# A change to a kernel

A Trainium2 kernel in raw Bass. Each change is traced through the code before it is run; then its result is given, and at the end why.

## The inputs

From the reference program:

~~~python
kernel_name = 'mk_conv_attn_hybrid_d4_conv_nchw128_r4_6cc230'
~~~

The reference program's inputs, by name, type and shape:

~~~text
x: float32 [32, 32, 16, 16]
L0_conv_g: float32 [32]
L0_conv_w_qkv: float32 [384, 32]
L0_conv_mem_kv: float32 [2, 4, 32, 4]
L0_conv_w_out: float32 [32, 128]
L0_conv_b_out: float32 [32]
L1_conv_weight_comp: float32 [32, 169]
L1_conv_kpe: float32 [1, 1, 51, 51]
L2_attn_v_matrix: float32 [4, 8, 1, 32, 32]
L2_attn_q_matrix: float32 [4, 8, 1, 32, 32]
L2_ffn_router_w: float32 [32, 8]
L2_ffn_router_b: float32 [8]
L2_ffn_expert_w: float32 [8, 32, 32]
L2_ffn_expert_b: float32 [8, 32]
L3_attn_Wq: float32 [32, 32]
L3_attn_bq: float32 [32]
L3_attn_Wk: float32 [32, 32]
L3_attn_bk: float32 [32]
L3_attn_Wv: float32 [32, 32]
L3_attn_bv: float32 [32]
L3_attn_Wu: float32 [32, 64]
L3_attn_bu: float32 [64]
L3_attn_pos_w: float32 [1023]
L3_attn_ln_gamma: float32 [64]
L3_attn_ln_beta: float32 [64]
L3_attn_Wf: float32 [64, 32]
L3_attn_bf: float32 [32]
L3_ffn_ffn_w1: float32 [33, 19, 32, 128]
L3_ffn_ffn_b1: float32 [33, 19, 128]
L3_ffn_ffn_w2: float32 [33, 19, 128, 32]
L3_ffn_ffn_b2: float32 [33, 19, 32]
L3_ffn_wq: float32 [33, 19, 32, 32]
L3_ffn_wk: float32 [33, 19, 32, 32]
L3_ffn_wv: float32 [33, 19, 32, 32]
L3_ffn_wo: float32 [33, 19, 32, 32]
L3_ffn_attn_mask: bool [33, 19]
L3_ffn_ffn_mask: bool [33, 19]
~~~

## The kernel

This version passes the check below. Parts that the changes do not touch are left out, as marked.

~~~python
import concourse.bass as bass
import numpy as np
from concourse import mybir
from contextlib import ExitStack
F32 = mybir.dt.float32
BF16 = mybir.dt.bfloat16
I32 = mybir.dt.int32
ALU = mybir.AluOpType
ACT = mybir.ActivationFunctionType
AXX = mybir.AxisListType.X
B, C, H, W = 32, 32, 16, 16
N = H * W
J, G = 4, 8
S = N // 128
COLS = G * N
CH = 512
NCH = COLS // CH
# ... lines 18 to 38 left out
        mm = pe.matmul(m.ps[32 * q:32 * q + 32, bank, 0:NQ], m.gather[:, g, :],
                       sq[:, g * N + q * NQ:g * N + (q + 1) * NQ], start=first, stop=final)
# ... lines 41 to 47 left out
    for bank, g0, g1 in SPREAD_SETS:
# ... lines 49 to 55 left out
    bank, g0, g1 = SPREAD_SETS[k // BANKS_FREE]
    at = (2 * k - g0) * NQ
# ... lines 58 to 60 left out
def keep_busy(pe, m, bank, n, what=None):
# ... lines 62 to 64 left out
def token_norm(m, sem, name, parts, outs, eps, mean_w, gamma=None, ready=None):
# ... lines 66 to 75 left out
    ps = m.ps
# ... lines 77 to 86 left out
        for half in range(2):
# ... lines 88 to 94 left out
        for half in range(2):
# ... lines 96 to 101 left out
    def run_dve(dve, first=None):
# ... lines 103 to 108 left out
        for half in range(2):
            dve.wait_ge(std_ready, half + 1)
            dve.reciprocal(m.rstd[:, half * NQ:(half + 1) * NQ],
# ... lines 112 to 144 left out
def linear_attention(nc, m, sem, d):
    ps = m.ps
# ... lines 147 to 199 left out
    def rows_of(j):
        return slice(32 * j, 32 * j + 32)
# ... lines 202 to 223 left out
    with nc.Block() as block:
        @block.tensor
        def _(pe):
# ... lines 227 to 238 left out
            def key_maxima(w):
# ... lines 240 to 242 left out
                pe.matmul(ps[:, j, :], m.wqkv[rows_of(j), 128:256], xn[rows_of(j), g * N:(g + 2) * N],
                          start=True, stop=True).then_inc(kproj_ready, 1)
            def value_round(r):
                if r:
                    pe.wait_ge(v_copied, RND * r)
                for i in range(RND):
                    for j in range(J):
                        mm = pe.matmul(ps[:, 4 + j, i * 128:(i + 1) * 128], xn[rows_of(j), tokens(RND * r + i)],
                                       m.wvo[rows_of(j), :], start=True, stop=True)
                mm.then_inc(v_ready, 1)
            def key_round(r):
                if r:
                    pe.wait_ge(kexp_done, 2 * r)
                for i in range(RND):
                    u = RND * r + i
                    for j in range(J):
                        o = ps[:, 4 + j, i * 128:(i + 1) * 128]
                        pe.matmul(o, m.lsel[rows_of(j), u // S, :], m.kmrow[rows_of(j), :], start=True, stop=False)
                    for j in range(J):
                        o = ps[:, 4 + j, i * 128:(i + 1) * 128]
                        mm = pe.matmul(o, xn[rows_of(j), tokens(u)], m.wqkv[rows_of(j), 128:256],
                                       start=False, stop=True)
                mm.then_inc(k_ready, 1)
            def query_round(r):
                if r:
                    pe.wait_ge(qsub_done, RND * r)
                for i in range(RND):
                    for j in range(J):
                        mm = pe.matmul(ps[:, j, i * 128:(i + 1) * 128], xn[rows_of(j), tokens(RND * r + i)],
                                       m.wqkv[rows_of(j), 0:128], start=True, stop=True)
# ... lines 273 to 282 left out
            def context(first, end):
                for bank, b0, b1 in W2_BANKS:
                    for b in range(max(first, b0), min(end, b1)):
                        g, j = divmod(b, J)
                        for s in range(S):
                            u = S * g + s
                            for h in range(HEADS):
                                mm = pe.matmul(ps[rows_of(h), bank, (b - b0) * 33:(b - b0 + 1) * 33],
                                               ek[:, u, j, rows_of(h)], m.vtok1[u][:, j, h, :],
# ... lines 292 to 319 left out
            for h in range(HEADS):
                mm = pe.matmul(ps[rows_of(h), 6, 0:33], m.kemt[:, rows_of(h)], m.memvo[:, h, :],
# ... lines 322 to 346 left out
            for k in range(NCH):
                wait_copied(pe, 4 * k + 2)
                wait_copied(pe, 4 * k + 3)
                for h in range(2):
                    for j in range(J):
                        g = 2 * k + h
                        mm = pe.matmul(ps[rows_of(j), k, h * N:(h + 1) * N], m.w2[:, g * J + j, :],
# ... lines 354 to 356 left out
        def _(dve):
# ... lines 358 to 375 left out
            dve.reciprocal(m.rstd[:, 0:NQ], m.rstd[:, NQ:2 * NQ]).then_inc(inv_ready, 1)
            dve.wait_ge(m.lasting_loaded, 16 * 2)
            dve.tensor_tensor(m.wobd[:, :].rearrange("p (h c) -> p h c", h=HEADS),
                              m.wo[:, None, :].broadcast_to([128, HEADS, C]),
                              m.blkone[:, 0:128:C].unsqueeze(2).broadcast_to([128, HEADS, C]),
# ... lines 381 to 400 left out
            def subtract_maxima(u):
                dve.tensor_reduce(by_head(q_stat(m.qmax, u)), q_bank(u), AXX, ALU.max).then_inc(qmax_ready, 1)
                dve.wait_ge(qmax_ready, u + 1)
                dve.tensor_tensor(q_unit(u), q_bank(u),
                                  by_head(q_stat(m.qmax, u)).unsqueeze(3).broadcast_to([128, J, HEADS, DH]),
                                  ALU.subtract).then_inc(qsub_done, 1)
            def invert_sums(u):
# ... lines 408 to 410 left out
                dve.reciprocal(q_stat(m.qinv, u), q_stat(m.qsum, u)).then_inc(qinv_ready, 1)
# ... lines 412 to 442 left out
            dve.reciprocal(m.ksum[:, :].unsqueeze(2), m.w2sum[:, :, C:C + 1]).then_inc(kinv_ready, 1)
# ... lines 444 to 446 left out
            dve.tensor_tensor(m.w2[:, :, :], m.w2sum[:, :, 0:C],
                              m.ksum[:, :, None].broadcast_to([128, B, C]), ALU.mult).then_inc(w2_scaled, 1)
# ... lines 449 to 456 left out
        def _(act):
# ... lines 458 to 465 left out
            def copy_values(u):
                i = u % RND
                act.activation(m.vtok1[u][:, :, :, 0:C],
                               ps[:, 4:8, i * 128:(i + 1) * 128].rearrange("p j (h c) -> p j h c", h=HEADS),
                               ACT.Copy).then_inc(v_copied, 1)
# ... lines 471 to 477 left out
            def copy_queries(u):
                act.wait_ge(qt_ready, u + 1)
                act.activation(qf_unit(u), turned_queries(u), ACT.Copy).then_inc(qt_copied, 1)
# ... lines 481 to 530 left out
        def _(pool):
# ... lines 532 to 541 left out
            for q, (lo, hi) in enumerate(CLASS_SPANS):
                n = hi - lo + 1
                pool.tensor_copy(m.wclass[:, :, R - hi:R - lo + 1],
                                 wc[:, CLASS0:CLASS0 + CLASSES, CLASS0 + q:CLASS0 + q + 1]
                                 .broadcast_to([C, CLASSES, n])).then_inc(classes, 1)
# ... lines 547 to 560 left out
            for half in range(2):
                g = slice(half * G // 2, (half + 1) * G // 2)
                pool.tensor_tensor(m.kmem[:, half * B // 2:(half + 1) * B // 2, :].rearrange("p (g j) c -> p g j c", j=J),
                                   m.kfac[:, :].rearrange("p (j g) -> p g j", j=J)[:, g, :].unsqueeze(3)
                                   .broadcast_to([128, G // 2, J, 33]),
                                   m.w2mem[:, None, None, :].broadcast_to([128, G // 2, J, 33]),
                                   ALU.mult).then_inc(memterm, 1)
            for u in range(UN):
                pool.wait_ge(qinv_ready, u + 1)
                pool.tensor_tensor(q_unit(u), q_unit(u), by_head(q_stat(m.qinv, u)).unsqueeze(3)
                                   .broadcast_to([128, J, HEADS, DH]), ALU.mult).then_inc(qnorm_done, 1)
def peripheral_convolution(nc, m, sem, d):
    ps = m.ps
# ... lines 574 to 606 left out
        bank = 4 if ci == LAST and s == 1 else (4 + ci) % 8
# ... lines 608 to 610 left out
    with nc.Block() as block:
# ... lines 612 to 684 left out
        def _(act):
            norm.act(act)
            for q in range(NCH):
                act.wait_ge(yt_ready, q + 1)
                act.activation(zt[:, :].rearrange("p (s g x) -> p g s x", s=S, g=G)[:, 2 * q:2 * q + 2],
                               ps[:, q, :].rearrange("p (g s x) -> p g s x", g=2, s=S),
                               ACT.Copy).then_inc(yt_copied, 1)
            for w in made_by[0]:
                act.wait_ge(t_ready, w + 1)
                act.activation(T[:, order[w][0], :], ps[:, w % 4, :], ACT.Copy).then_inc(t_copied_a, 1)
            def copy_out(ci):
                act.wait_ge(out_ready, ci + 1)
                act.activation(m.co[:, ci, :], ps[:, (4 + ci) % 8, 0:N],
                               ACT.Copy).then_inc(out_copied, 1)
            copy_out(0)
            for ci in range(C // 4):
# ... lines 701 to 703 left out
                if ci < LAST:
                    act.activation(token[:, :, :, 4 * ci:4 * ci + 4],
                                   ps[:, (4 + ci) % 8, N:2 * N].rearrange("p (s cc b) -> p s b cc", s=S, cc=4),
                                   ACT.Copy).then_inc(token_copied_a, 1)
                else:
                    act.activation(token_part(ci, 0), by_image(token_half(ci, 0)), ACT.Copy).then_inc(token_copied_a, 1)
        @block.gpsimd
        def _(pool):
            norm.pool(pool)
            for spent in m.spent[0]:
                pool.sem_clear(spent)
        @block.vector
        def _(dve):
# ... lines 717 to 720 left out
            for w in made_by[1]:
# ... lines 722 to 724 left out
                dve.tensor_tensor(T[:, t, :].rearrange("p (c x) -> p c x", c=C),
                                  ps[:, w % 4, :].rearrange("p (c x) -> p c x", c=C),
                                  m.kmat[:, half, None, y * W:(y + 1) * W].broadcast_to([128, C, W]),
# ... lines 728 to 737 left out
def linear_transformer(nc, m, sem):
    ps = m.ps
# ... lines 740 to 770 left out
    def spread(dve, dst, src):
        return dve.tensor_tensor(dst.rearrange("p g (j c) -> p g j c", j=J),
                                 src.unsqueeze(2).broadcast_to([128, GH, J, 32]),
                                 m.blkone[:, :].rearrange("p (j c) -> p j c", j=J).unsqueeze(1)
                                 .broadcast_to([128, GH, J, 32]), ALU.mult)
    norm = token_norm(m, sem, "ln1", [m.x], [m.z], EPS_T, m.blkmean)
    with nc.Block() as block:
# ... lines 778 to 843 left out
        def _(pool):
            for spent in m.spent[1]:
                pool.sem_clear(spent)
        @block.vector
        def _(dve):
            norm.dve(dve)
            for hf in HALVES:
                dve.wait_ge(g_ready[hf], 1)
                dve.tensor_tensor(half(gbd, hf), by_batch(ps[:, 5 + 2 * hf, :]),
                                  m.blkone[:, None, :].broadcast_to([128, GH, 128]), ALU.mult).then_inc(g_masked[hf], 1)
            for L in range(LAYERS):
                for hf in HALVES:
# ... lines 856 to 858 left out
                    dve.scalar_tensor_tensor(half(m.amat, hf), by_batch(bank_mw(hf)), 1.0 / (N * ZHEADS),
                                             m.ident32[:, None, :].broadcast_to([128, GH, 32]),
# ... lines 861 to 878 left out
        def _(act):
            norm.act(act)
            for q in range(NCH):
                act.wait_ge(zt_ready, q + 1)
                act.activation(zt[:, q * CH:(q + 1) * CH], ps[:, q, :], ACT.Copy).then_inc(zt_copied, 1)
            for L in range(LAYERS):
                for q in range(NCH):
                    hf = q // (NCH // 2)
                    act.wait_ge(p_ready[hf], NCH // 2 * L + q % (NCH // 2) + 1)
                    act.activation(m.pmat[:, 2 * q:2 * q + 2, :].rearrange("p g d -> p (g d)"), ps[:, q, :],
                                   ACT.Copy).then_inc(p_copied[hf], 1)
                for hf in HALVES:
                    if L < LAYERS - 1:
                        act.wait_ge(r_ready[hf], L + 1)
                        act.activation(half(m.rmat, hf), by_batch(bank_rg(hf)), ACT.Copy).then_inc(r_copied[hf], 1)
                    act.wait_ge(wt_ready[hf], L + 1)
                    act.activation(half(m.wt, hf), by_batch(bank_mw(hf)), ACT.Copy).then_inc(wt_copied[hf], 1)
def mixture_of_experts(nc, m, sem):
    ps = m.ps
# ... lines 898 to 920 left out
    with nc.Block() as block:
# ... lines 922 to 980 left out
        def _(dve):
# ... lines 982 to 989 left out
            def choose_experts(half):
                l, k, one, sel = (lots(t, half) for t in (m.lg, m.key, m.one1, m.sel2))
                most, place, share, second = (m.stat[:, i, half * HT:(half + 1) * HT] for i in range(4))
                rank = m.rank[:, None, :].broadcast_to(bc)
                def over(t):
                    return t.unsqueeze(2).broadcast_to(bc)
                dve.wait_ge(logits_ready, half + 1)
                step(dve.tensor_tensor(l, ps[:, (0, 5)[half], 0:HT * E].rearrange("p (t e) -> p t e", e=E),
                                       m.rb[:, None, :].broadcast_to(bc), ALU.add))
# ... lines 999 to 1014 left out
                step(dve.reciprocal(share, place))
# ... lines 1016 to 1040 left out
        def _(act):
# ... lines 1042 to 1045 left out
            for half in range(2):
                act.wait_ge(gt_ready, half + 1)
                act.activation(m.gt[:, half * 1024:(half + 1) * 1024], turned_gates(half),
                               ACT.Copy).then_inc(gt_copied, 1)
        @block.gpsimd
        def _(pool):
            pool.memset(m.gparts[:, :, 3, :], 0.0).then_inc(parts_made, 1)
            for spent in m.spent[2]:
                pool.sem_clear(spent)
def squared_attention(nc, m, sem):
    ps = m.ps
    z = m.z
    vm = m.vm
    vtok = m.tmpA
# ... lines 1060 to 1074 left out
    pv_ready = sem("sa_pv_ready")
# ... lines 1076 to 1081 left out
    def rows_of(j):
        return slice(32 * j, 32 * j + 32)
# ... lines 1084 to 1086 left out
    with nc.Block() as block:
        @block.tensor
        def _(pe):
# ... lines 1090 to 1103 left out
            def scores(u0):
# ... lines 1105 to 1112 left out
                for s in range(S):
                    at = g * N + s * 128
                    for u in (u0, u0 + 1):
                        for k in range(2):
                            rows = rows_of(2 * order[u][2] + k)
# ... lines 1118 to 1121 left out
            def position(g):
                pe.wait_ge(v_done, g // 2 + 1)
                for s in range(S):
                    pe.matmul(ps[:, 6 + g % 2, N:2 * N], vtok[:, (2 * g + s) * 128:(2 * g + s + 1) * 128],
                              m.relt[:, s, :], start=(s == 0), stop=(s == S - 1))
            def values(u0):
# ... lines 1128 to 1136 left out
                for s in range(S):
                    at = 0 if s == 0 else N
                    for k in range(2):
                        for u in (u0, u0 + 1):
                            j = 2 * order[u][2] + k
                            mm = pe.matmul(ps[rows_of(j), 6 + g % 2, s * 128:N], vm[:, (2 * g + s) * J + j, h, :],
                                           m.att[:, u % SLOTS, k, at:at + N - s * 128],
                                           start=(h == 0 and s == 0), stop=(h == AH - 1 and s == S - 1))
                            if k == 1 and s == S - 1:
                                mm.then_inc(pv_ready, 1)
# ... lines 1147 to 1152 left out
        def _(dve):
# ... lines 1154 to 1159 left out
            def copy_out(g):
                dve.wait_ge(pv_ready, UG * (g + 1))
# ... lines 1162 to 1166 left out
            for k in range(NCH):
                dve.wait_ge(v_ready, k + 1)
                dve.tensor_tensor(vtok[:, k * CH:(k + 1) * CH].rearrange("p (a d) -> p a d", d=32),
                                  ps[:, NCH + k, :].rearrange("p (a d) -> p a d", d=32),
                                  m.bv[:, None, :].broadcast_to([128, 16, 32]), ALU.add).then_inc(v_biased, 1)
            for u in range(NU):
                dve.wait_ge(scores_ready, u + 1)
                if u >= SLOTS:
                    dve.wait_ge(pv_ready, u - SLOTS + 1)
                dve.tensor_tensor(diagonal(u),
                                  ps[:, 2 * (u % 3):2 * (u % 3) + 2, :]
                                  .rearrange("p k (d n) -> p k d n", n=128)[:, :, 0:3:2, :],
                                  m.causal[:, None, None, :].broadcast_to([128, 2, 2, 128]),
# ... lines 1180 to 1188 left out
        def _(act):
# ... lines 1190 to 1196 left out
            def silu_values(k):
                c = slice(k * CH, (k + 1) * CH)
                act.wait_ge(v_biased, k + 1)
                act.activation(vtok[:, c], vtok[:, c], ACT.Silu).then_inc(v_done, 1)
# ... lines 1201 to 1206 left out
            def spread_values(first, end):
                act.wait_ge(v_done, end)
                t = slice(4 * J * first, 4 * J * end)
                for h in range(AH):
                    c = slice(AHD * h, AHD * (h + 1))
                    act.activation(vm[:, t, h, c], vtok[:, first * CH:end * CH].rearrange("p (t d) -> p t d", d=32)[:, :, c],
                                   ACT.Copy).then_inc(v_spread, 1)
# ... lines 1214 to 1224 left out
                if u == NCH + 2:
                    spread_values(1, NCH)
            silu(NU - 2)
# ... lines 1228 to 1233 stand in the diff
    gamma = [(m.gam[:, i:i + 1], m.bet[:, i:i + 1]) for i in range(2)]
    norm = token_norm(m, sem, "sa_norm", [m.sa, m.pa], [m.sa, m.pa], EPS_A, m.blkmean64, gamma)
    u_ready = sem("sa_u_ready")
# ... lines 1237 to 1240 left out
    both = ((1, m.pa), (0, m.sa))
# ... lines 1242 to 1294 left out
    return n + 3
def routed_blocks(nc, m, sem):
    ps = m.ps
# ... lines 1298 to 1304 stand in the diff
    ut, vtok = m.tmpA, m.tmpB
    go = {e: sem("rb_go_" + e) for e in ("sp", "pe", "act", "pool", "dve")}
    tables = sem("rb_tables")
    zeroed = sem("rb_zeroed")
    ctl = sem("rb_ctl")
    cleared = sem("rb_cleared")
    added = sem("rb_added")
    NLOAD = 3
# ... lines 1313 to 1319 stand in the diff
    RELU_A, RELU_V = (0, 1, 2, 4, 6), (3, 5, 7)
    sets = []
    for p in range(2):
        sets.append({name: sem(f"rb{p}_{name}") for name in NAMES})
    def rows_of(j):
        return slice(32 * j, 32 * j + 32)
    def pair(h):
        return (2, 3) if h == 0 else (0, 1)
    def scored(g, h):
        return 2 * g + h + 1
    def state(eng, name, regs, p):
        eng.wait_ge(go[name], 1)
        eng.reg_load(regs, m.state[0:1, 4 * p:4 * p + 3])
        eng.sem_clear(go[name])
# ... lines 1334 to 1348 left out
    def wait_relu(eng, sg, r):
        if r in RELU_A:
            eng.wait_ge(sg["relu_a"], RELU_A.index(r) + 1)
        else:
            eng.wait_ge(sg["relu_v"], RELU_V.index(r) + 1)
    def registers(eng, name):
        return [eng.alloc_register(f"{name}_{r}") for r in ("step", "op", "code")]
    with nc.Block() as block:
        @block.sync
        def _(sp):
            regs = registers(sp, "sp")
            sp.dma_start(m.atab[:, :], m.d_atab).then_inc(tables, 16)
            def body(p):
# ... lines 1362 to 1366 left out
                with sp.If(sp.snap(regs[2]) > 1):
                    sp.dma_start(m.wsm[p].rearrange("d k (j c) -> d k j c", j=J),
                                 row(m.d_small)[0].rearrange("d (k c) -> d k c", k=4)[:, :, None, :]
                                 .broadcast_to([C, 4, J, C])).then_inc(sg["matrices"], 16)
                with sp.Else():
                    sp.nop()
                sp.dma_start(m.w1[p], row(m.d_w1).broadcast_to([J, C, HID])).then_inc(sg["up_loaded"], 16)
                sp.dma_start(m.b1[:, p:p + 1], row(m.d_b1)[0]).then_inc(sg["loaded"], 16)
                sp.dma_start(m.w2f[p], row(m.d_w2)[0]).then_inc(sg["loaded"], 16)
                sp.dma_start(m.b2[:, p:p + 1], row(m.d_b2).broadcast_to([J, C, 1])).then_inc(sg["loaded"], 16)
# ... lines 1377 to 1385 left out
        def _(pe):
            regs = registers(pe, "pe")
            def body(p, leading=False):
                sg, old = sets[p], sets[1 - p]
                def scores(g, j, half):
                    cols = slice(g * N, (g + 1) * N)
                    at = g * N + half * 128
                    return pe.matmul(ps[:, j, half * N:(half + 1) * N], ut[rows_of(j), at:at + 128], h[rows_of(j), cols],
                                     start=True, stop=True)
                def shift(g, j):
# ... lines 1396 to 1398 left out
                    return pe.matmul(ps[:, turned_bank(g, j), :].rearrange("p (t n) -> p t n", t=S),
                                     m.sel[rows_of(j), g, :], m.mrow[rows_of(j), g % 2, None, :].broadcast_to([32, S, N]),
                                     start=True, stop=False)
                def turned(g, j, t):
                    at = g * N + t * 128
                    mm = pe.matmul(ps[:, turned_bank(g, j), t * N:(t + 1) * N], h[rows_of(j), at:at + 128],
                                   ut[rows_of(j), g * N:(g + 1) * N], start=False, stop=(t == S - 1))
                    if t == S - 1:
                        mm.then_inc(sg["st_ready"], 1)
                def pair_scores(g, h_):
                    for half in range(S):
                        for j in pair(h_):
                            mm = scores(g, j, half)
# ... lines 1412 to 1417 stand in the diff
                    mm.then_inc(sg["m_ready"], 1)
                def pair_turned(g, i):
                    a, b = 2 * i, 2 * i + 1
                    if i == 0:
                        pe.wait_ge(sg["m_copied"], g + 1)
                    shift(g, a)
                    shift(g, b)
# ... lines 1425 to 1432 stand in the diff
                                mm = scores(g + 2, j, t)
                            if t == S - 1:
                                mm.then_inc(sg["s_ready"], 1)
                        turned(g, a, t)
                        turned(g, b, t)
                def values(g):
                    pe.wait_ge(sg["exp_done"], J * (g + 1))
                    if g >= 1:
                        pe.wait_ge(sg["y_kept"], g)
# ... lines 1442 to 1450 stand in the diff
                            mm = pe.matmul(ps[rows_of(j), 6, N:2 * N], m.ones32[:, :], m.esum[:, g % 2, j, :],
                                           start=True, stop=True)
                    else:
                        for t in range(S):
# ... lines 1455 to 1461 stand in the diff
                              start=True, stop=True).then_inc(sg["u_ready"], 1)
                def token_values(q, bank):
# ... lines 1464 to 1468 left out
                def attention():
# ... lines 1470 to 1483 left out
                    pe.sem_inc(old["through"], 1)
                    token_values(0, 4)
                    for i in range(2):
                        pe.wait_ge(sg["max_done"], scored(0, i))
# ... lines 1488 to 1490 left out
                    maxima(0)
                    token_values(1, 5)
                    pe.wait_ge(sg["vt_copied"], 2)
                    for g in range(G):
                        pair_turned(g, 0)
                        if g == 0:
                            token_values(2, 6)
                        elif g == 1:
# ... lines 1499 to 1510 stand in the diff
                    sums(G - 1)
                def feed_forward():
                    pe.wait_ge(sg["up_loaded"], 16)
                    def up(r):
# ... lines 1515 to 1517 left out
                        for i in range(2):
                            j = 2 * half + i
                            mm = pe.matmul(ps[:, 2 * (r % 3) + i, :], m.w1[p][rows_of(j), :],
# ... lines 1521 to 1527 stand in the diff
                        pe.wait_ge(sg["loaded"], 16 * NLOAD)
                        pe.wait_ge(sg["first_relu"], 1)
# ... lines 1530 to 1536 stand in the diff
                    first_token()
                    for k in range(NCH):
                        if k + 1 < NCH:
                            chunk_up(k + 1)
                        if k == 0:
# ... lines 1542 to 1547 stand in the diff
                        wait_relu(pe, sg, 2 * k + 1)
                        for j in range(J):
                            mm = pe.matmul(ps[32 * j:32 * j + 32, 7 - k % 2, :], m.w2f[p], m.z1[:, (J * k + j) % 8, :],
                                           start=True, stop=True)
                        mm.then_inc(sg["z2_ready"], 1)
                    state(pe, "pe", regs, 1 - p)
                def without_attention():
# ... lines 1555 to 1563 stand in the diff
                    state(pe, "pe", regs, 1 - p)
                if leading:
                    with pe.If(pe.snap(regs[2]) > 1):
# ... lines 1567 to 1584 left out
            pe.sem_inc(sets[1]["z2_copied"], NCH)
# ... lines 1586 to 1593 left out
        def _(act):
            regs = registers(act, "act")
            def body(p):
                sg = sets[p]
                def attention():
                    for k, bank in enumerate((4, 5, 7, 6)):
                        act.wait_ge(sg["u_ready"], k + 1)
                        act.activation(ut[:, k * CH:(k + 1) * CH], ps[:, bank, :], ACT.Copy).then_inc(sg["u_copied"], 1)
                    def copy_values(k, bank):
                        act.wait_ge(sg["vt_ready"], k + 1)
                        act.activation(vtok[:, k * CH:(k + 1) * CH], ps[:, bank, :], ACT.Copy).then_inc(sg["vt_copied"], 1)
                    copy_values(0, 4)
                    act.wait_ge(sg["m_ready"], 1)
                    act.activation(m.mrow[:, 0, :], m_ps(0), ACT.Copy).then_inc(sg["m_copied"], 1)
# ... lines 1608 to 1625 stand in the diff
                    act.activation(h[:, k * CH:(k + 1) * CH], ps[:, 7 - k % 2, :], ACT.Identity,
                                   bias=m.b2[:, p:p + 1]).then_inc(sg["z2_copied"], 1)
                def feed_forward():
# ... lines 1629 to 1632 left out
                    def relu(r):
                        act.wait_ge(sg["z1_ready"], r + 1)
                        if r >= 4:
                            act.wait_ge(sg["z2_ready"], (r - 4) // 2 + 1)
                        act.activation(hidden_pair(r), ps[:, up_pair(r), :], ACT.Relu, bias=m.b1[:, p:p + 1])\
                            .then_inc(sg["relu_a"], 1)
# ... lines 1639 to 1656 left out
                act.sem_inc(sg["through"], 1)
            gate.act(act)
            act.activation(m.warm[:, :], m.eps[0:1, 0:1], ACT.Exp)
            act.sem_inc(sets[1]["through"], 1)
            state(act, "act", regs, 0)
            in_turns(act, regs, body)
            act.activation(m.warm[:, :], m.eps[0:1, 0:1], ACT.Copy).then_inc(finished, 1)
        @block.gpsimd
        def _(pool):
# ... lines 1666 to 1668 left out
            def body(p):
                sg, old = sets[p], sets[1 - p]
                def split(g):
                    mx = m.mx[:, g, :].rearrange("p (j s) -> p s j", s=S)
                    part = [m.parts[:, g % 2, :, :, 3 * g + i] for i in range(3)]
                    pool.wait_ge(sg["max_done"], scored(g, 1))
                    if g >= 2:
                        pool.wait_ge(sg["m_ready"], g - 1)
                    pool.tensor_copy(part[0], mx).then_inc(sg["parts"], 1)
                    pool.wait_ge(sg["parts"], 4 * g + 1)
                    pool.tensor_tensor(m.left[:, :, :], mx, part[0], ALU.subtract).then_inc(sg["parts"], 1)
                    pool.wait_ge(sg["parts"], 4 * g + 2)
                    pool.tensor_copy(part[1], m.left[:, :, :]).then_inc(sg["parts"], 1)
# ... lines 1682 to 1705 stand in the diff
                    pool.sem_clear(old[name])
                pool.sem_inc(cleared, 1)
                with pool.If(pool.snap(regs[2]) > 1):
# ... lines 1709 to 1715 left out
        def _(dve):
            regs = registers(dve, "dve")
            def choose(p, again=True, row=None, read=None):
# ... lines 1719 to 1730 left out
                if read is not None:
                    dve.sem_inc(read, 1)
# ... lines 1733 to 1735 left out
                if again:
                    dve.wait_ge(cleared, 1)
                    dve.sem_clear(cleared)
# ... lines 1739 to 1744 left out
                for x in go.values():
                    dve.sem_inc(x, 1)
# ... lines 1747 to 1749 left out
                dve.sem_clear(ctl)
            def candidates():
                next_codes(dve, m, ctl, m.cprod[:, :, :])
                dve.sem_clear(ctl)
            def body(p):
                sg = sets[p]
                def attention():
# ... lines 1757 to 1761 left out
                    def maximum(g, h_):
                        a = pair(h_)[0]
                        dve.wait_ge(sg["s_ready"], scored(g, h_))
                        dve.tensor_reduce(m.mx[:, g, 2 * a:2 * a + 4], ps[:, a:a + 2, :].rearrange("p i (s m) -> p (i s) m", s=S),
                                          AXX, ALU.max).then_inc(sg["max_done"], 1)
# ... lines 1767 to 1793 stand in the diff
                    choose(1 - p, row=ps[0:1, 7, 64:64 + NOPS], read=sg["first_read"])
                    def relu(r):
                        dve.wait_ge(sg["z1_ready"], r + 1)
                        if r >= 4:
                            dve.wait_ge(sg["z2_ready"], (r - 4) // 2 + 1)
                        dve.tensor_scalar(hidden_pair(r), ps[:, up_pair(r), :], m.b1[:, p:p + 1], 0.0, ALU.add,
                                          ALU.max).then_inc(sg["relu_v"], 1)
# ... lines 1801 to 1804 left out
                    attention()
                with dve.Else():
                    candidates()
# ... lines 1808 to 1814 stand in the diff
            def first_choice():
                dve.wait_ge(gate.done, 1)
                choose(0, again=False)
            gate.dve(dve, first_choice)
            dve.sem_inc(sets[1]["through"], 1)
# ... lines 1820 to 1826 left out
def place(nc, m, ctx):
    def sb(name, shape, dt=F32):
        return ctx.enter_context(nc.sbuf_tensor(name, shape, dt))
    m.ps = ctx.enter_context(nc.psum_tensor("ps", [128, 8, CH], F32))
# ... lines 1831 to 1837 left out
    def view(at, names, dims, dt=F32, base=R_):
        size = 1
        for d in dims:
            size *= d
        t = base[:, at:at + (size // 2 if dt == BF16 else size)]
        if dt != F32:
            t = t.bitcast(dt)
        if len(dims) == 1:
            return t
        letters = "abcde"[:len(dims)]
        kw = {letters[i]: dims[i] for i in range(1, len(dims))}
        return t.rearrange(f"p ({' '.join(letters)}) -> p {' '.join(letters)}", **kw)
# ... lines 1850 to 1857 left out
    at = 2064
# ... lines 1859 to 1872 left out
    at = 2 * r
# ... lines 1874 to 1882 left out
    at = 3 * r + COLS + 1024
# ... lines 1884 to 1886 left out
    at = 0
# ... lines 1888 to 1903 left out
    m.et = view(2 * r, "", [2, J, S * N])
    m.yz = view(2 * r + 4096, "", [G, 2 * N])
    m.atab = view(3 * r, "", [512])
    m.sel = view(3 * r, "", [G, 128], BF16)
    m.esum = view(3 * r + 3072, "", [2, J, N])
    m.parts = view(3 * r + 1792, "", [2, S, J, 32], BF16)
# ... lines 1910 to 1915 stand in the diff
        for dims in dims_of:
            out.append(view(at, "", dims, base=t))
# ... lines 1918 to 1960 left out
    at = COLS + 12 * N + 6 * CH + 2 * N
# ... lines 1962 to 1986 left out
def load_first(nc, m, sem, d):
# ... lines 1988 to 1995 left out
    with nc.Block() as block:
# ... lines 1997 to 2025 left out
        def _(dve):
# ... lines 2027 to 2034 left out
            dve.reciprocal(m.inv8[:, :], m.std8[:, :]).then_inc(inv, 1)
# ... lines 2036 to 2039 left out
def second_norm(m, sem, d):
# ... lines 2041 to 2053 left out
    def run_dve(dve):
# ... lines 2055 to 2060 left out
        dve.reciprocal(m.inv8[:, :], m.std8[:, :]).then_inc(inv, 1)
# ... lines 2062 to 2067 left out
    def run_act(act):
        for s, t in enumerate((m.ol, m.orr)):
            act.activation(m.onehot[s][:, :], t[:, :], ACT.Copy).then_inc(cast, 1)
        act.wait_ge(m.loaded_classes, 16 * 16)
        for s in range(2):
            act.activation(m.bparts[s][:, 0, :], rest[s], ACT.Copy).then_inc(cast, 1)
        act.wait_ge(moments, G)
        act.activation(m.std8[:, :], m.bag[:, 1:2 * G:2], ACT.Sqrt, bias=m.eps[:, 0:1]).then_inc(std, 1)
        for s in range(2):
            act.wait_ge(left, s + 1)
            act.activation(m.bparts[s][:, 1, :], rest[s], ACT.Copy).then_inc(cast, 1)
# ... lines 2079 to 2090 left out
def prepare(dve, m, made):
# ... lines 2092 to 2100 left out
    for i in range(3):
        step(dve.tensor_copy(m.ebpart[:, i, :], m.ebrep[:, :]))
        step(dve.tensor_tensor(m.ebrep[:, :], m.ebrep[:, :], m.ebpart[:, i, :], ALU.subtract))
        step(dve.tensor_tensor(m.ebbd[:, i, :].rearrange("p (j c) -> p j c", j=J),
                               m.ebpart[:, i, None, :].broadcast_to([128, J, C]),
                               m.jmask[:, :, None].broadcast_to([128, J, C]), ALU.mult))
    step(dve.tensor_copy(m.sele[:, :, :], m.sele32[:, :, :]))
    step(dve.tensor_copy(m.wt[:, :, :], m.ident32[:, None, :].broadcast_to([128, G, 32])))
# ... lines 2109 to 2119 left out
    step(dve.tensor_tensor(base, m.rs[:, :].unsqueeze(2).broadcast_to(bc), m.ro[:, None, :].broadcast_to(bc), ALU.add))
# ... lines 2121 to 2123 left out
def conv_attn_hybrid(nc, d):
    m = Mem()
    with ExitStack() as ctx:
        place(nc, m, ctx)
# ... lines 2128 to 2131 left out
        m.tables_loaded = ctx.enter_context(nc.semaphore("tables_loaded"))
        m.early_loaded = ctx.enter_context(nc.semaphore("early_loaded"))
        m.lasting_loaded = ctx.enter_context(nc.semaphore("lasting_loaded"))
        m.loaded = ctx.enter_context(nc.semaphore("loaded"))
        m.loaded_classes = ctx.enter_context(nc.semaphore("loaded_classes"))
        m.classes_stored = ctx.enter_context(nc.semaphore("classes_stored"))
        m.loaded_kpe = ctx.enter_context(nc.semaphore("loaded_kpe"))
        sems = []
        def held(stack):
            def sem(name):
                sems.append(stack.enter_context(nc.semaphore(name)))
                return sems[-1]
            return sem
        early = ctx.enter_context(ExitStack())
        sem = held(early)
        load_first(nc, m, sem, d)
        linear_attention(nc, m, sem, d)
        m.spent = [list(sems)]
        sems.clear()
        middle = ctx.enter_context(ExitStack())
        sem = held(middle)
        peripheral_convolution(nc, m, sem, d)
        m.spent.append(list(sems))
        sems.clear()
        late = ctx.enter_context(ExitStack())
# ... lines 2157 to 2168 stand in the diff
    p = np.arange(128)
    f = np.float32
    out = {"ident": np.eye(128, dtype=f),
# ... lines 2172 to 2175 left out
           "rank": np.broadcast_to(np.arange(E, 0, -1), (128, E)).astype(f),
# ... lines 2177 to 2189 left out
    out["headmask"] = np.broadcast_to(np.arange(32)[None, :] // AHD == np.arange(AH)[:, None],
# ... lines 2191 to 2266 left out
~~~

## The check

Each version is built for the chip and then run in the instruction-level simulator with its race detector on. The run must end, and the outputs must be finite and agree with the reference within bounds. A version can fail by a data race, a semaphore race, a deadlock, NaN or inf, wrong values, a read of memory that it has not written, or a refusal by the build. The simulator fills memory that was never written with NaN and refuses most reads of bytes that still belong to an earlier tile.

## Change 1, to the kernel above

~~~diff
--- before.py
+++ after.py
@@ -1228,6 +1228,8 @@
         @block.gpsimd
         def _(pool):
             pool.memset(vm[:, :, :, :], 0.0).then_inc(v_zeroed, 1)
+            for spent in m.spent[3]:
+                pool.sem_clear(spent)
             for u in range(1, NU, 2):
                 pool.wait_ge(causal_done, u + 1)
                 pool.tensor_tensor(diagonal(u), diagonal(u), diagonal(u), ALU.mult).then_inc(diag_squared[1], 1)
@@ -1298,7 +1300,7 @@
     h = m.h
     RING = (4, 5, 7)
     def m_ps(g):
-        return ps[:, 7 if g == 0 else 0, 0:N // 2].bitcast(BF16)
+        return ps[:, 7 if g == 0 else 2, 0:N // 2].bitcast(BF16)
     def turned_bank(g, j):
         return RING[(J * g + j) % 3]
     gate = m.gate
@@ -1313,7 +1315,8 @@
     PE_TURNS = 4
     NAMES = ("loaded", "up_loaded", "matrices", "mats_ready", "mats_masked", "u_ready", "u_copied", "vt_ready",
              "vt_copied", "s_ready", "max_done", "parts", "m_ready", "m_copied", "st_ready", "exp_done", "pv_ready",
-             "y_kept", "halves_added", "inv_done", "y_done", "z1_ready", "relu_a", "relu_v", "z2_ready",
+             "y_kept", "halves_added", "sums_ready", "sums_turned", "sums_inverted", "inv_done", "y_even", "y_odd",
+             "z1_ready", "relu_a", "relu_v", "z2_ready",
              "z2_copied", "first_up", "first_relu", "first_ready", "first_read", "through")
     finished = sem("rb_finished")
     stored = sem("rb_stored")
@@ -1412,6 +1415,8 @@
                     mm.then_inc(sg["s_ready"], 1)
                 def maxima(g):
                     pe.wait_ge(sg["parts"], 4 * (g + 1))
+                    if 1 <= g < G - 1:
+                        pe.wait_ge(sg["max_done"], scored(g + 1, 0))
                     for s in range(S):
                         mm = pe.transpose(m_ps(g)[:, s * 128:(s + 1) * 128],
                                           m.parts[:, g % 2, s, :, :].rearrange("p j r -> p (j r)"), m.identb[:, :])
@@ -1425,8 +1430,6 @@
                     ahead = g + 2 < G
                     if ahead:
                         pe.wait_ge(sg["max_done"], scored(g + 1, i))
-                        if i == 1:
-                            pe.wait_ge(sg["m_copied"], g + 2)
                     for t in range(S):
                         if ahead:
                             for j in pair(i):
@@ -1442,9 +1445,12 @@
                     for t in range(S):
                         for j in range(J):
                             at = (2 * g + t) * 128 + 32 * j
-                            pe.matmul(ps[rows_of(j), 6, 0:N], vtok[:, at:at + 32],
-                                      m.et[:, g % 2, j, t * N:(t + 1) * N], start=(t == 0), stop=(t == S - 1))
+                            mm = pe.matmul(ps[rows_of(j), 6, 0:N], vtok[:, at:at + 32],
+                                           m.et[:, g % 2, j, t * N:(t + 1) * N], start=(t == 0), stop=(t == S - 1))
+                    mm.then_inc(sg["pv_ready"], 1)
                 def sums(g):
+                    if g >= 1:
+                        pe.wait_ge(sg["sums_turned"], g)
                     if g < G - 1:
                         pe.wait_ge(sg["halves_added"], g + 1)
                         for j in range(J):
@@ -1455,7 +1461,7 @@
                             for j in range(J):
                                 mm = pe.matmul(ps[rows_of(j), 6, N:2 * N], m.ones32[:, :],
                                                m.et[:, g % 2, j, t * N:(t + 1) * N], start=(t == 0), stop=(t == S - 1))
-                    mm.then_inc(sg["pv_ready"], 1)
+                    mm.then_inc(sg["sums_ready"], 1)
                 def project(k, bank):
                     pe.wait_ge(old["z2_copied"], k + 1)
                     pe.matmul(ps[:, bank, :], m.sabd[:, :], h[:, k * CH:(k + 1) * CH],
@@ -1499,12 +1505,12 @@
                             pe.wait_ge(sg["vt_copied"], NCH)
                         if g >= 1:
                             values(g - 1)
-                        if g + 1 < G:
-                            maxima(g + 1)
                         pair_turned(g, 1)
                         if g == 0:
                             pe.wait_ge(sg["vt_copied"], 3)
                             token_values(3, 6)
+                        if g + 1 < G:
+                            maxima(g + 1)
                         if g >= 1:
                             sums(g - 1)
                     values(G - 1)
@@ -1521,7 +1527,8 @@
                                            h[rows_of(j), k * CH:(k + 1) * CH], start=True, stop=True)
                         mm.then_inc(sg["z1_ready"], 1)
                     def chunk_up(k):
-                        pe.wait_ge(sg["y_done"], 2 * (k + 1))
+                        pe.wait_ge(sg["y_even"], k + 1)
+                        pe.wait_ge(sg["y_odd"], k + 1)
                         up(2 * k)
                         up(2 * k + 1)
                     def first_token():
@@ -1530,7 +1537,7 @@
                         pe.matmul(ps[0:1, 7, 64:64 + C], m.ztok[:, 0:1], m.w2f[p], start=True, stop=False)
                         pe.matmul(ps[0:1, 7, 64:64 + C], m.b2[0:C, p:p + 1], m.ident32[0:C, :],
                                   start=False, stop=True).then_inc(sg["first_ready"], 1)
-                    pe.wait_ge(sg["y_done"], 1)
+                    pe.wait_ge(sg["y_even"], 1)
                     pe.matmul(ps[:, 7, 0:1], m.w1[p][0:C, :], h[0:C, 0:1], start=True, stop=True)\
                         .then_inc(sg["first_up"], 1)
                     chunk_up(0)
@@ -1542,6 +1549,7 @@
                             pe.wait_ge(sg["first_read"], 1)
                         if k == 1:
                             pe.wait_ge(sg["y_kept"], G)
+                            pe.wait_ge(sg["sums_turned"], G)
                         if k >= 2:
                             pe.wait_ge(sg["z2_copied"], k - 1)
                         wait_relu(pe, sg, 2 * k)
@@ -1555,9 +1563,12 @@
                     pe.wait_ge(old["z2_copied"], NCH)
                     pe.sem_inc(old["through"], 1)
                     pe.sem_inc(sg["y_kept"], G)
-                    pe.sem_inc(sg["y_done"], G)
+                    pe.sem_inc(sg["sums_turned"], G)
+                    pe.sem_inc(sg["y_even"], NCH)
+                    pe.sem_inc(sg["y_odd"], NCH)
                 def without_feed_forward():
-                    pe.wait_ge(sg["y_done"], G)
+                    pe.wait_ge(sg["y_even"], NCH)
+                    pe.wait_ge(sg["y_odd"], NCH)
                     pe.wait_ge(sg["up_loaded"], 16)
                     pe.wait_ge(sg["loaded"], 16 * NLOAD)
                     pe.sem_inc(sg["z2_copied"], NCH)
@@ -1608,18 +1619,19 @@
                     copy_values(1, 5)
                     def keep(g):
                         act.wait_ge(sg["pv_ready"], g + 1)
-                        act.activation(m.yz[:, g, :], ps[:, 6, :], ACT.Copy).then_inc(sg["y_kept"], 1)
+                        act.activation(m.yz[:, g, 0:N], ps[:, 6, 0:N], ACT.Copy).then_inc(sg["y_kept"], 1)
                     for g in range(G):
                         for j in range(J):
                             act.wait_ge(sg["st_ready"], J * g + j + 1)
                             if g >= 2 and j == 0:
                                 act.wait_ge(sg["pv_ready"], g - 1)
+                                act.wait_ge(sg["halves_added"], g - 1)
                             act.activation(m.et[:, g % 2, j, :], ps[:, turned_bank(g, j), :], ACT.Exp)\
                                 .then_inc(sg["exp_done"], 1)
                             if g == 0 and j % 2:
                                 copy_values(2 + j // 2, 6)
-                        if g >= 1:
-                            keep(g - 1)
+                            if g >= 1 and j == 1:
+                                keep(g - 1)
                     keep(G - 1)
                 def down(k):
                     act.wait_ge(sg["z2_ready"], k + 1)
@@ -1682,24 +1694,25 @@
                     pool.wait_ge(sg["parts"], 4 * g + 3)
                     pool.tensor_tensor(part[2], m.left[:, :, :], part[1], ALU.subtract).then_inc(sg["parts"], 1)
                 def normalise(g):
-                    pool.wait_ge(sg["inv_done"], 2 * (g + 1))
+                    pool.wait_ge(sg["inv_done"], g + 1)
                     pool.tensor_tensor(h[:, g * N:(g + 1) * N], m.yz[:, g, 0:N], m.yz[:, g, N:2 * N],
-                                       ALU.mult).then_inc(sg["y_done"], 1)
+                                       ALU.mult).then_inc(sg["y_even"], 1)
                 def add_halves(g):
                     pool.wait_ge(sg["exp_done"], J * (g + 1))
                     if g >= 2:
-                        pool.wait_ge(sg["pv_ready"], g - 1)
+                        pool.wait_ge(sg["sums_ready"], g - 1)
                     pool.tensor_tensor(m.esum[:, g % 2, :, :], m.et[:, g % 2, :, 0:N], m.et[:, g % 2, :, N:2 * N],
                                        ALU.add).then_inc(sg["halves_added"], 1)
                 def attention():
-                    for g in range(G + 1):
-                        if g < G:
-                            split(g)
-                        if g >= 2:
-                            add_halves(g - 2)
-                        if g >= 4:
-                            normalise(g - 4)
-                    for g in range(G - 3, G):
+                    split(0)
+                    split(1)
+                    for g in range(G - 1):
+                        add_halves(g)
+                        if g + 2 < G:
+                            split(g + 2)
+                        if g >= 2 and g % 2 == 0:
+                            normalise(g - 2)
+                    for g in range(G - 2 - G % 2, G, 2):
                         normalise(g)
                 pool.wait_ge(old["through"], 3)
                 for name in NAMES:
@@ -1767,27 +1780,37 @@
                     def copy_maxima(g):
                         dve.wait_ge(sg["m_ready"], g + 1)
                         dve.tensor_copy(m.mrow[:, g % 2, :], m_ps(g)).then_inc(sg["m_copied"], 1)
-                    def invert(g, half):
-                        at = N + half * N // 2
-                        dve.wait_ge(sg["y_kept"], g + 1)
-                        dve.reciprocal(m.yz[:, g, at:at + N // 2], m.yz[:, g, at:at + N // 2]).then_inc(sg["inv_done"], 1)
+                    def invert(g):
+                        dve.wait_ge(sg["sums_ready"], g + 1)
+                        dve.transpose(m.sumt[:, :], ps[:, 6, N:2 * N]).then_inc(sg["sums_turned"], 1)
+                        dve.wait_ge(sg["sums_turned"], g + 1)
+                        dve.reciprocal(m.sinv[:, :], m.sumt[:, 0:N:32]).then_inc(sg["sums_inverted"], 1)
+                    def spread_inverses(g):
+                        dve.wait_ge(sg["sums_inverted"], g + 1)
+                        dve.transpose(m.yz[:, g, N:2 * N].rearrange("p (b c) -> p b c", c=32),
+                                      m.sinv[:, :].unsqueeze(2).broadcast_to([128, N // 32, 32])).then_inc(sg["inv_done"], 1)
+                        if g % 2:
+                            dve.wait_ge(sg["inv_done"], g + 1)
+                            dve.wait_ge(sg["y_kept"], g + 1)
+                            dve.tensor_tensor(h[:, g * N:(g + 1) * N], m.yz[:, g, 0:N], m.yz[:, g, N:2 * N],
+                                              ALU.mult).then_inc(sg["y_odd"], 1)
                     for g in range(2):
                         for i in range(2):
                             maximum(g, i)
                     for g in range(G):
                         if g + 2 < G:
                             maximum(g + 2, 0)
+                        if g >= 2:
+                            spread_inverses(g - 2)
                         if g + 1 < G:
                             copy_maxima(g + 1)
-                        if g >= 2:
-                            invert(g - 2, 0)
                         if g + 2 < G:
                             maximum(g + 2, 1)
-                        if g >= 2:
-                            invert(g - 2, 1)
-                    for g in range(G - 2, G):
-                        for half in range(2):
-                            invert(g, half)
+                        if g >= 1:
+                            invert(g - 1)
+                    spread_inverses(G - 2)
+                    invert(G - 1)
+                    spread_inverses(G - 1)
                 def feed_forward():
                     dve.wait_ge(sg["loaded"], 16 * NLOAD)
                     dve.wait_ge(sg["first_ready"], 1)
@@ -1808,7 +1831,8 @@
                 with dve.If(dve.snap(regs[2]) < 3):
                     feed_forward()
                 with dve.Else():
-                    dve.wait_ge(sg["y_done"], G)
+                    dve.wait_ge(sg["y_even"], NCH)
+                    dve.wait_ge(sg["y_odd"], NCH)
                     choose(1 - p)
                     state(dve, "dve", regs, 1 - p)
                 dve.sem_inc(sg["through"], 1)
@@ -1910,6 +1934,8 @@
     m.mrow = view(3 * r + 2048, "", [2, N], BF16)
     m.mx = view(3 * r + 2304, "", [G, J * S])
     m.left = view(3 * r + 2368, "", [S, J])
+    m.sumt = view(3 * r + 5120, "", [N])
+    m.sinv = view(3 * r + 5120 + N, "", [N // 32])
     m.z1 = view(2 * r - 8 * CH, "", [8, CH])
     def packed(t, dims_of):
         out, at = [], 0
@@ -2157,12 +2183,17 @@
         sem = held(late)
         linear_transformer(nc, m, sem)
         m.spent.append(list(sems))
-        sem = held(ctx)
+        sems.clear()
+        experts = ctx.enter_context(ExitStack())
+        sem = held(experts)
         early.close()
         middle.close()
         mixture_of_experts(nc, m, sem)
+        m.spent.append(list(sems))
+        sem = held(ctx)
         late.close()
         squared_attention(nc, m, sem)
+        experts.close()
         routed_blocks(nc, m, sem)
 def constants():
     import numpy as np
~~~

### Trace

1. Hunks in order.
- squared_attention, Pool: clears `m.spent[3]` after the `vm` memset.
- `m_ps(g)` for g≥1 moves from bank 0 to bank 2.
- `NAMES` gains sums_ready, sums_turned, sums_inverted, y_even, y_odd and loses y_done.
- `maxima` gains a max_done wait, and `pair_turned` loses its m_copied wait at i==1.
- `values` increments pv_ready. `sums` waits on sums_turned and increments sums_ready. `maxima(g+1)` moves after `pair_turned(g, 1)`.
- feed-forward and bypass waits use y_even/y_odd.
- ACT: `keep` copies only `yz[:, g, 0:N]`, after exp j=1. The exp of j=0 also waits on halves_added.
- Pool: new order, with `normalise` for even g only.
- DVE: transposes and reciprocal through `m.sumt`/`m.sinv`, and odd-g products.
- `m.sumt`, `m.sinv` views; the experts' semaphores are released.

2. Do the experts' semaphores get cleared before reuse? `sems.clear()` precedes `sem = held(experts)`, and `m.spent.append(list(sems))` makes index 3 exactly the experts' list. Squared attention holds its own under `ctx` while experts is still open, so the clears touch none of its semaphores. `experts.close()` comes after that block. Late's semaphores were cleared as `m.spent[2]` in the experts' block. This closes.

3. Is bank 2 free for `maxima`? `pair(0)` is (2,3).
- Trip g=0: `pair_turned(0,0)` writes scores(2) into banks 2 and 3. `maxima(1)` waits for max_done ≥ scored(2,0) = 5, so they have been read.
- Trip g=3: `maxima(4)` waits for scored(5,0) = 11.
- Trip g=6: `maxima(7)` has no such wait, but parts ≥ 32 comes from split(7), which waited for max_done ≥ 16.
- The next writer of bank 2, `pair_turned(g+1, 0)`, first waits for m_copied ≥ g+2. The wait removed at i==1 guarded bank 0, which `m_ps` no longer uses. This closes.

4. Is `mrow` overwritten early? copy_maxima(g+1) writes the slot that shift(g-1) read. It waits for m_ready g+2, whose matmul follows those shifts on PE, and the Trainium skill states that matmuls complete in program order. This closes.

5. Can the queues block each other? Middle trip g=3.
- PE `pair_turned(3,0)` needs m_copied 4 and max_done 9, both from DVE trip 2.
- `values(2)` needs exp_done 12 and y_kept 2. ACT gives the latter as keep(1) in its trip 2.
- `pair_turned(3,1)` needs max_done 10, from DVE trip 2.
- `maxima(4)` needs parts 20, from split(4) in Pool trip 2, and max_done 11, from the start of DVE trip 3.
- `sums(2)` needs sums_turned 2 (invert(1), DVE trip 2) and halves_added 3 (Pool trip 2).
- ACT keep(2) after exp(3,1) needs pv_ready 3, from `values(2)`, which asks only for exp_done 12.

No cycle appears. At the end, Pool normalises 0, 2, 4 in the loop and `range(6, 8, 2)` gives 6. DVE does 1, 3, 5, 7. So y_even and y_odd reach 4 = NCH, and chunk k's two groups 2k and 2k+1 are covered by k+1 of each.

6. Is the transpose arithmetic right? After `ones32`, all 32 rows of block j hold the same sums. With 32×32 blocks, `sumt[32j+a, 32b]` is the sum of token 32b+a, so `sinv[32j+a, b]` is its inverse. Transposing the broadcast gives `yz[32j+a, g, N+32b+c] = sinv[32j+c, b]`, token 32b+c. This is right. fp32 reads of PSUM by VectorE are allowed. `sumt` starts at 3r+5120, exactly where `esum` (3072+2048) ends. The region's total length is left out.

7. Are `sumt` and `sinv` reused safely? spread_inverses(g-1) precedes invert(g) in DVE order, and each reciprocal's completion is waited for through sums_inverted before the next transpose overwrites `sumt`. The read of `sinv` by spread(g-1) precedes reciprocal(g) on the same in-order queue, with the waits of invert(g) between. This closes.

8. Who orders `yz[:, g, 0:N]`, written by ACT in `keep(g)`, before its readers? Odd g: `dve.wait_ge(sg["y_kept"], g + 1)` stands before the product. Even g: Pool's `normalise(g)` waits only `inv_done` ≥ g+1. Before the change the invert that raised inv_done had itself waited on y_kept. Now the chain is inv_done ← sums_inverted ← sums_turned ← sums_ready, and none of these asks for y_kept.

9. Does another wait cover it? For g=0, normalise(0) runs in Pool trip 2 after add_halves(2), which waited for exp_done ≥ 12. keep(0) stands before exp(1,2), exp number 7, on ACT's strict FIFO, so it is covered. For g=4, Pool trip 6 has waited for exp_done ≥ 28, and keep(4) stands after exp 22. Covered.

10. For g=6, Pool runs normalise(6) after the loop. Its latest exp wait is still 28, that is, groups 0 to 6. keep(6) stands in ACT's trip 7 after exp(7,1), exp number 30. So Pool itself does not cover it.

Follow the remaining path. inv_done 7 comes from spread_inverses(6), which needs sums_inverted 7, hence invert(6) and sums_ready 7. PE's `sums(6)` follows `values(6)`, which asks for y_kept ≥ 6 (keep(5)), and `pair_turned(7,1)`. It waits for sums_turned 6 and halves_added 7. DVE's spread_inverses(5) asks for y_kept ≥ 6 only.

11. Could the left-out lines of `shift` supply the order? Both shifts of `pair_turned(7,1)` precede its `turned` calls, so neither can wait for exp(7,2) without blocking for ever: that exp needs st_ready 31, which comes later. The most they can ask is exp_done 30, and exp 30 stands before keep(6). `values(7)` asks for y_kept 7, but it is issued after sums(6) and does not gate invert(6) or spread_inverses(6). So ACT's write of `yz[:, 6, 0:N]` and Pool's read of it have no order between them.

12. Is bank 6 shared by two engines at once? `keep(g)` reads `ps[:, 6, 0:N]` after pv_ready, while `sums(g)` writes `ps[rows_of(j), 6, N:2 * N]` without waiting for y_kept. Likewise DVE's transpose reads N:2N while `values(g+1)` may write 0:N, with no sums_turned wait in `values`. The columns are disjoint, but the Trainium skill's PSUM page says a collision goes by bank and 32-partition quadrant, whatever the columns. Previously pv_ready followed both halves and `values` waited for y_kept, which kept the bank to one engine. This is a second unordered pair, now in every group.

13. `et` reuse: exp(g,0) waits for pv_ready g-1 and halves_added g-1, so `values(g-2)` and add_halves(g-2) have finished. `sums(7)` reads `et` directly, with no later exp in this body. `esum` reuse waits for sums_ready g-1. These close.

14. No deadlock and no arithmetic fault shows. Two orderings are missing: accesses of bank 6 by PE against ACT or DVE, met first in time if the check goes by bank, and the read of `yz[:, 6, 0:N]` in normalise(6), unordered by bytes against keep(6). Timing may well put keep(6) first, so values could come out right, but a race detector should report the missing order. The forecast is a data race.

Verdict before the run: it fails with a data race (chance of passing: 14 in 100).

### Result

The version failed with a data race.

~~~text
PsumBankConflict: PSUM bank conflict (core 0): PE WRITE(ps) and the earlier Activation READ(ps) both use PSUM bank 6, partitions 0-31, and nothing orders them: the earlier instruction is Activation instruction #331 and engine PE is only synchronized with Activation instructions through #329.
Prior Instruction I-7968 : ACT Activation wait:S[rb1_pv_ready]>=1 out=[dt.float32@R_set+20480:[[32768, 128], [1, 256]]] in=[dt.float32@ps_set+3072:[[4096, 128], [1, 256]], 0, 1, 0] func=ActivationFunctionType.Copy  update:S[rb1_y_kept]++1
Current Instruction I-5619 :  PE Matmult wait:S[rb1_halves_added]>=1 out=[dt.float32@ps_set+3328:[[4096, 32], [1, 256]]] in=[dt.float32@R_set+27648:[[32768, 128], [1, 256]], dt.float32@ones32_set:[[32, 128], [1, 32]]] start_tensor_calc=True stop_tensor_calc=True tile_size=(128, 32) tile_position=(0, 0) 
~~~

## Trying a fix

Step 12 found it. The message pairs `keep(0)` (#331, `ps_set+3072`, `rb1_y_kept`) with `sums(0)` (`ps_set+3328`, waiting `rb1_halves_added`>=1) in bank 6, partitions 0-31. The repair must order both directions: `sums` after `keep`, and the next `values` after DVE's transpose.

~~~diff
--- before.py
+++ after.py
@@ -1442,5 +1442,5 @@
                     pe.wait_ge(sg["exp_done"], J * (g + 1))
                     if g >= 1:
-                        pe.wait_ge(sg["y_kept"], g)
+                        pe.wait_ge(sg["sums_turned"], g)
                     for t in range(S):
                         for j in range(J):
@@ -1450,6 +1450,5 @@
                     mm.then_inc(sg["pv_ready"], 1)
                 def sums(g):
-                    if g >= 1:
-                        pe.wait_ge(sg["sums_turned"], g)
+                    pe.wait_ge(sg["y_kept"], g + 1)
                     if g < G - 1:
                         pe.wait_ge(sg["halves_added"], g + 1)
~~~

Bank 6 now passes in turn from `values(g)` to `keep(g)`, `sums(g)`, `invert(g)` and `values(g+1)`. `sums_ready` also carries the `y_kept` order to `normalise(6)`, closing step 10. The waits form no cycle: `keep(g)` needs only exp(g+1,1), whose scores precede `values(g)`, and `invert(g-1)` follows `sums(g-1)` of the preceding trip. The risk left is a hidden fault, such as an overlap of `m.sumt` or `m.sinv` with an unprinted view. Chance of passing: 82 in 100.

The patched version passed the check.

The run confirms that the patched version builds and passes; it was not run on a chip. The patch cures both pairings of step 12 in bank 6 and keeps the split signals, giving up the overlap of `sums(g)` with `keep(g)` and of `values(g)` with `invert(g-1)`. The forecast's "`keep(g)` needs only exp(g+1,1)" is false: it also waits for `pv_ready` ≥ g+1, and `keep(7)` follows exp(7,3). Neither hunk was tested alone.

## Why change 1 failed

Two engines may not access one PSUM bank in one 32-partition quadrant at once, whatever the columns; the Trainium skill's PSUM page gives the rule. Before the change `pv_ready` followed both halves, and `values` waited for `y_kept`.

A chip would be harmed if the two overlap: the page reports `PSUM_COLLISION` and wrong data in colliding reads, disjoint columns included. How often they overlap here was not run.

The trace in hindsight. The forecast of a data race was right. Step 12 decided it, and step 14 ranked it first. The last bullet of step 5 is false where it says that `values(2)` asks only for `exp_done` 12: it also waits for `y_kept` ≥ 2, as an earlier bullet of that step says. That wait makes no cycle, since `keep(1)` stands in ACT's trip 2.

The second fault of steps 8 to 11, `normalise(6)` without `y_kept`, was not reported, since the run stopped earlier. The patched version lacks it: `sums(6)` waits for `y_kept` ≥ 7, and `inv_done` ≥ 7 follows from `sums(6)`. The DVE-against-`values` pair of step 12 is also absent there. Steps 12 and 14 missed a third pairing in bank 6: ACT's read in `keep(g)` against DVE's read in the transpose of `invert(g)`, for `sums_ready` did not follow `y_kept`. By the PSUM page's rule two reads collide as well. In the patched version `sums(g)` waits for `keep(g)`, which orders this pair too.

The passing run agrees with the closures on deadlock and transpose arithmetic in steps 5 and 6. Step 6 left the region's length open, and the patched version passes with the same views.

To carry over. When one completion signal for a PSUM bank is split in two so that its halves are drained separately, check every pair of accesses to that bank by different engines, PE writes against drains and one drain against the other, by bank and quadrant, not by column. Then check which later consumers relied on the wait that was removed.
